# A change to a kernel

A Trainium2 kernel in raw Bass. Each change is traced through the code before it is run; then its result is given, and at the end why.

## The inputs

From the reference program:

~~~python
kernel_name = 'mk_cond_seq_d2_seqx_r8_93f5f1'
~~~

The reference program's inputs, by name, type and shape:

~~~text
x: float32 [32, 128, 128]
cond_2048: float32 [32, 256]
mask_BxS_ik0: int32 [32, 128]
mask_BxSx1_fk1: float32 [32, 128, 1]
L0_cond_norm_scale: float32 [128]
L0_cond_norm_bias: float32 [128]
L0_cond_Wq: float32 [128, 128]
L0_cond_bq: float32 [128]
L0_cond_Wk: float32 [128, 128]
L0_cond_bk: float32 [128]
L0_cond_Wv: float32 [128, 128]
L0_cond_bv: float32 [128]
L0_cond_film_emb_W: float32 [256, 256]
L0_cond_film_emb_b: float32 [256]
L0_cond_film_norm_scale: float32 [128]
L0_cond_film_norm_bias: float32 [128]
L0_cond_film_out_W: float32 [128, 128]
L0_cond_film_out_b: float32 [128]
L1_cond_ln_w: float32 [128]
L1_cond_ln_b: float32 [128]
L1_cond_Wq: float32 [128, 128]
L1_cond_bq: float32 [128]
L1_cond_Wk: float32 [128, 128]
L1_cond_bk: float32 [128]
L1_cond_Wv: float32 [128, 128]
L1_cond_bv: float32 [128]
L1_cond_W_emb: float32 [256, 256]
L1_cond_b_emb: float32 [256]
L1_cond_ln2_w: float32 [128]
L1_cond_ln2_b: float32 [128]
L1_cond_W_out: float32 [128, 128]
L1_cond_b_out: float32 [128]
~~~

## The kernel

This version passes the check below.

~~~python
from contextlib import ExitStack
import concourse.bass as bass
from concourse import mybir
F32 = mybir.dt.float32
F16 = mybir.dt.float16
BF16 = mybir.dt.bfloat16
I32 = mybir.dt.int32
ALU = mybir.AluOpType
ACT = mybir.ActivationFunctionType
AX = mybir.AxisListType
NSEQ, T, D, E = 32, 128, 128, 256
HEADS = (16, 8)
G = 4
SPL = NSEQ // G
NSTEP = 2 * SPL
EPS = 1e-5
Q, K, V, O = range(4)
NV = 10
V_G1, V_B1, V_BS, V_BT, V_G2, V_B2 = range(4, NV)
def cond_attention(nc, x, cond, mask0, mask1, vectors, weights, emb_w, out):
    ctx = ExitStack()
    with ctx:
        def sb(name, shape, dt=F32):
            return ctx.enter_context(nc.sbuf_tensor(name, shape, dt))
        def two(name, shape, dt=F32):
            return [sb(f"{name}{p}", shape, dt) for p in (0, 1)]
        def sem(name):
            return ctx.enter_context(nc.semaphore(name))
        ident = sb("ident", [128, 128])
        ident16 = sb("ident16", [128, 128], F16)
        ones = sb("ones", [128, 512])
        ones16 = sb("ones16", [2, 128], F16)
        head_of = [sb(f"head_of{l}", [128, HEADS[l]]) for l in (0, 1)]
        same_head = [sb(f"same_head{l}", [128, 128]) for l in (0, 1)]
        spread = [sb(f"spread{l}", [G * HEADS[l], 512], F16) for l in (0, 1)]
        neg_half = sb("neg_half", [128, G])
        w_raw = sb("w_raw", [128, 2, 4, 128])
        w_gain = sb("w_gain", [128, 2, 3, 128])
        w_hi = sb("w_hi", [128, 2, 3, 128], F16)
        w_lo = sb("w_lo", [128, 2, 3, 128], F16)
        w_emb = sb("w_emb", [128, 2, 2, 256])
        vec_rows = sb("vec_rows", [2 * NV, 128])
        vec_cols = sb("vec_cols", [128, 2 * NV])
        bias_row = sb("bias_row", [1, 2, 512])
        shift_rep = sb("shift_rep", [128, 2, 4])
        bias_hi = sb("bias_hi", [4, 2, 512], F16)
        bias_part = sb("bias_part", [4, 2, 512], F16)
        bias2 = sb("bias2", [4, 2, 4, 128], F16)
        k_rows = sb("k_rows", [4, 2, 128], F16)
        plus_minus = sb("plus_minus", [4, 1])
        ones_34 = sb("ones_34", [4, 1])
        mask_rows = sb("mask_rows", [4, NSTEP * G * T], BF16)
        bq_col = sb("bq_col", [128, 2])
        cond_sb = sb("cond_sb", [NSEQ, E])
        cond_half = sb("cond_half", [NSEQ, E])
        cond_tanh = sb("cond_tanh", [NSEQ, E])
        cond_silu = sb("cond_silu", [NSEQ, E])
        cond_t = sb("cond_t", [128, 2, NSEQ])
        mask0_i = sb("mask0_i", [NSEQ, T], I32)
        mask1_f = sb("mask1_f", [NSEQ, T])
        valid_raw = sb("valid_raw", [NSEQ, T])
        n_valid = sb("n_valid", [NSEQ, 3])
        valid0 = sb("valid0", [NSEQ, T])
        mterm1 = sb("mterm1", [NSEQ, T])
        mparts = sb("mparts", [NSEQ, 4, T], BF16)
        ones_rows = sb("ones_rows", [2 * NSEQ, 2, T], BF16)
        valid = sb("valid", [128, 2 * NSEQ])
        film_1s = sb("film_1s", [128, 2 * NSEQ])
        film_2s = sb("film_2s", [128, 2 * NSEQ])
        film_3s = sb("film_3s", [128, 2 * NSEQ])
        film_a = sb("film_a", [128, 2 * NSEQ])
        film_b = sb("film_b", [128, 2 * NSEQ])
        xs = sb("xs", [128, NSTEP * G, 128])
        x_now = two("x_now", [128, G, 128])
        x_sums = two("x_sums", [128, G, 6])
        x_stat = two("x_stat", [128, G, 2])
        x_adj = two("x_adj", [128, 2, G])
        x_rstd = two("x_rstd", [128, G])
        xn = two("xn", [128, G, 128])
        xh_t = two("xh_t", [128, 512], F16)
        xl_t = two("xl_t", [128, 512], F16)
        q_nmax = two("q_nmax", [128, G * 16], F16)
        q_nmax_t = two("q_nmax_t", [64, 128], F16)
        eq_t = two("eq_t", [128, 512])
        k_nmax = two("k_nmax", [128, G])
        ek_t = two("ek_t", [128, 512])
        k_sum = two("k_sum", [128, G])
        k_rsum = two("k_rsum", [128, G])
        ekn_t = two("ekn_t", [128, 512])
        ek = two("ek", [128, 512])
        v_sb = two("v_sb", [128, 512])
        attn = [two(f"attn{l}_", [128, G, 128 + HEADS[l]]) for l in (0, 1)]
        q_rsum = two("q_rsum", [128, G, 16])
        y_sb = two("y_sb", [128, 512])
        y_sums = two("y_sums", [128, G, 6])
        y_stat = two("y_stat", [128, G, 2])
        y_adj = two("y_adj", [128, 2, G])
        y_rstd = two("y_rstd", [128, G])
        yn = two("yn", [128, G, 128])
        u_t = two("u_t", [128, 512])
        tanh_t = two("tanh_t", [128, 512])
        h_t = two("h_t", [128, 512])
        b_xt, b_q, b_k, b_v, b_kv, b_out = (
            ctx.enter_context(nc.psum_tensor("b_" + n, [128, 512], F32)) for n in ("xt", "q", "k", "v", "kv", "out"))
        b_y = ctx.enter_context(nc.psum_tensor("b_y", [128, G, 256], F32))
        x_loaded = [sem(f"x_loaded{i}") for i in (0, 1)]
        x_in = [sem(f"x_in{i}") for i in (0, 1)]
        x_now_in = [sem(f"x_now_in{i}") for i in (0, 1)]
        w_in = [sem(f"w_in{l}") for l in (0, 1)]
        vec_in, emb_in, cond_in, mask_in, brow_in, mrow_in = (
            sem(n) for n in ("vec_in", "emb_in", "cond_in", "mask_in", "brow_in", "mrow_in"))
        setup = ("ones ident shapes0 shapes1 pool_link mask_parts mask_ones ones16 "
                 "cond_half cols cond_tanh cond_silu cond_cols film valid0 valid_cols dve_link "
                 "cols_ps valid_ps cond_ps film_ps")
        R = {n: sem("r_" + n) for n in setup.split()}
        RL = {n: [sem(f"r_{n}{l}") for l in (0, 1)]
              for n in "w_gain w_hi w_lo shift bias_ps bq biases".split()}
        names = ("xsums xstat xadj xrstd xnorm xt xh xl qm qmax qmaxt qmaxT qc eq k kmax kexp krsum ekn ekt ek "
                 "v vs kv at y qrsum ynorm ysums ystat yadj yrstd z zt u th h out res dout")
        S = {n: sem("s_" + n) for n in names.split()}
        def wait(eng, name, value):
            if isinstance(value, int) and value <= 0:
                return
            eng.wait_ge(S[name], value)
        def wait_apart(eng, *pairs):
            on_register = [(name, eng.lower_val(value)) for name, value in pairs
                           if not isinstance(value, int)]
            for name, value in pairs:
                if isinstance(value, int):
                    wait(eng, name, value)
            if on_register:
                eng.wait_ge(R["ones"], 1)
            for name, value in on_register:
                eng.wait_ge(S[name], value)
        def bodies(eng, body, extra):
            def single(t, extra=None):
                body(t, t // 2, t % 2, *[(s // SPL if 0 <= s < NSTEP else None) for s in (t + 1, t, t - 1, t - 2, t - 3, t - 4)],
                     extra=extra or (lambda t, point: None))
            def loop(first, end, layer):
                with eng.Fori(0, (end - first) // 2) as pair:
                    for j in (0, 1):
                        body(pair * 2 + (first + j), pair + first // 2, j, *[layer] * 6)
            for t in range(4):
                single(t, extra)
            loop(4, SPL, 0)
            for t in range(SPL, NSTEP + 4):
                single(t)
        def cols(t, n):
            return bass.ds(t * n, n)
        def one(i):
            return slice(i * 128, (i + 1) * 128)
        def flat(ap):
            return ap.rearrange("p b d -> p (b d)")
        def by_seq(ap):
            return ap.rearrange("p (b d) -> p b d", b=G)
        block = ctx.enter_context(nc.Block())
        @block.sync
        def _(sp):
            def group(array, g):
                return array[cols(g, G)].rearrange("b t d -> t b d")
            def for_residual(g, p):
                sp.dma_start(xs[:, cols(g, G), :], group(x, g)).then_inc(x_in[p], 16)
            sp.dma_start(x_now[0][:, :, :], group(x, 0)).then_inc(x_now_in[0], 16)
            sp.dma_start(w_raw[:, 0], weights[:, 0]).then_inc(w_in[0], 16)
            sp.dma_start(bias_row[0:1], vectors[:, 0:4, :].rearrange("l v d -> l (v d)").unsqueeze(0)
                         ).then_inc(brow_in, 16)
            sp.dma_start(x_now[1][:, :, :], group(x, 1)).then_inc(x_now_in[1], 16)
            sp.dma_start(cond_sb[:, :], cond).then_inc(cond_in, 16)
            sp.wait_ge(R["mask_ones"], 1)
            for j in (0, 1):
                sp.dma_start(mask_rows[j:j + 1, :], ones_rows[:, j, :]).then_inc(mrow_in, 16)
            sp.wait_ge(R["mask_parts"], 1)
            for l in (0, 1):
                for j in (0, 1):
                    sp.dma_start(mask_rows[2 + j:3 + j, l * NSEQ * T:(l + 1) * NSEQ * T], mparts[:, 2 * l + j, :]
                                 ).then_inc(mrow_in, 16)
            sp.dma_start(w_raw[:, 1], weights[:, 1]).then_inc(w_in[1], 16)
            sp.dma_start(w_emb[:, :, :, :], emb_w).then_inc(emb_in, 16)
            def next_input(s, p, src, *written):
                wait_apart(sp, ("xsums", s - 1), ("xnorm", s - 1), *written)
                sp.dma_start(x_now[p][:, :, :], src).then_inc(x_loaded[p], 16)
            with sp.Fori(0, SPL // 2 - 1) as pair:
                for j in (0, 1):
                    s = pair * 2 + (2 + j)
                    next_input(s, j, group(x, s))
                    for_residual(s - 2, j)
            for g in (SPL - 2, SPL - 1):
                for_residual(g, g % 2)
            with sp.Fori(0, SPL // 2) as pair:
                for j in (0, 1):
                    s = pair * 2 + (SPL + j)
                    next_input(s, j, xs[:, cols(s, G), :], ("res", pair * 2 + (1 + j)))
            with sp.Fori(0, SPL // 2) as pair:
                for j in (0, 1):
                    wait_apart(sp, ("res", pair * 2 + (SPL + 1 + j)))
                    sp.dma_start(group(out, pair * 2 + j), xs[:, cols(pair * 2 + (SPL + j), G), :]).then_inc(S["dout"], 16)
            sp.wait_ge(S["dout"], 16 * SPL)
        @block.gpsimd
        def _(pool):
            made = [0]
            def step(ins):
                made[0] += 1
                ins.then_inc(R["pool_link"], 1)
                pool.wait_ge(R["pool_link"], made[0])
            nc.gpsimd.memset(ones[:], 1.0).then_inc(R["ones"], 1)
            pool.wait_ge(R["ones"], 1)
            nc.gpsimd.memset(neg_half[:], -0.5)
            step(nc.gpsimd.affine_select(out=ident[:], in_=ones[:, 0:128], pattern=[[-1, 128]], base=0,
                                         channel_multiplier=1, compare_op=ALU.is_equal, fill=0.0))
            nc.gpsimd.tensor_copy(ident16[:], ident[:]).then_inc(R["ident"], 1)
            def shapes(l):
                h, dh = HEADS[l], 128 // HEADS[l]
                step(nc.gpsimd.affine_select(out=head_of[l][:], in_=ones[:, 0:h], pattern=[[-dh, h]], base=0,
                                             channel_multiplier=1, compare_op=ALU.is_ge, fill=0.0))
                step(nc.gpsimd.affine_select(out=head_of[l][:], in_=head_of[l][:], pattern=[[dh, h]], base=dh - 1,
                                             channel_multiplier=-1, compare_op=ALU.is_ge, fill=0.0))
                step(nc.gpsimd.affine_select(out=spread[l][:], in_=ones[0:G * h, :], pattern=[[1, 512]], base=0,
                                             channel_multiplier=-dh, compare_op=ALU.is_ge, fill=0.0))
                step(nc.gpsimd.affine_select(out=spread[l][:], in_=spread[l][:], pattern=[[-1, 512]], base=dh - 1,
                                             channel_multiplier=dh, compare_op=ALU.is_ge, fill=0.0))
                step(nc.gpsimd.tensor_copy(same_head[l][:, :].rearrange("c (h e) -> c h e", h=h),
                                           head_of[l][:, :].unsqueeze(2).broadcast_to([128, h, dh])))
                step(nc.gpsimd.tensor_copy(attn[l][0][:, :, 128:128 + h],
                                           head_of[l][:, :].unsqueeze(1).broadcast_to([128, G, h])))
                nc.gpsimd.tensor_copy(attn[l][1][:, :, 128:128 + h],
                                      head_of[l][:, :].unsqueeze(1).broadcast_to([128, G, h])
                                      ).then_inc(R[f"shapes{l}"], 1)
            def rstd(name, adj, rstd_, s):
                wait(pool, name + "adj", s + 1)
                nc.gpsimd.tensor_tensor(rstd_[:, :], adj[:, 1, :], neg_half[:, :], ALU.pow).then_inc(
                    S[name + "rstd"], 1)
            def norm(name, src, adj, rstd_, dst, s, done, *free):
                wait_apart(pool, (name + "rstd", s + 1), *free)
                for i in range(G):
                    last = nc.gpsimd.tensor_scalar(dst[:, i, :], src[:, i, :], adj[:, 0, i:i + 1], rstd_[:, i:i + 1],
                                                   ALU.add, ALU.mult)
                last.then_inc(S[done], 1)
            rstd("x", x_adj[0], x_rstd[0], 0)
            norm("x", x_now[0], x_adj[0], x_rstd[0], xn[0], 0, "xnorm")
            shapes(0)
            def body(t, m, p, n, a, b, c, d, e, extra=lambda t, point: None):
                q = 1 - p
                if n is not None:
                    rstd("x", x_adj[q], x_rstd[q], t + 1)
                    norm("x", x_now[q], x_adj[q], x_rstd[q], xn[q], t + 1, "xnorm", ("xt", t))
                if c is not None:
                    rstd("y", y_adj[p], y_rstd[p], t - 2)
                    norm("y", by_seq(y_sb[p][:, :]), y_adj[p], y_rstd[p], yn[p], t - 2, "z",
                         ("zt", t - 3))
                if a is not None:
                    wait_apart(pool, ("krsum", t + 1), ("ekt", t - 1))
                    for i in range(G):
                        last = nc.gpsimd.tensor_scalar(ekn_t[p][:, one(i)], ek_t[p][:, one(i)],
                                                       k_rsum[p][:, i:i + 1], 1.0, ALU.mult, ALU.mult)
                    last.then_inc(S["ekn"], 1)
                extra(t, 0)
            bodies(pool, body, lambda t, point: shapes(1) if t == 0 else None)
        @block.vector
        def _(dve):
            made = [0]
            def step(ins):
                made[0] += 1
                ins.then_inc(R["dve_link"], 1)
                dve.wait_ge(R["dve_link"], made[0])
            def sums_of(name, src, sums, which=range(G)):
                for i in which:
                    last = nc.vector.bn_stats(sums[:, i, :], src(i))
                if i == G - 1:
                    last.then_inc(S[name + "sums"], 1)
            def stats_of(name, sums, stat, s, *free):
                wait_apart(dve, (name + "sums", s + 1), *free)
                for i in range(G):
                    last = nc.vector.bn_aggr(stat[:, i, :], sums[:, i, :])
                last.then_inc(S[name + "stat"], 1)
            def vec(l, v):
                return vec_cols[:, l * NV + v:l * NV + v + 1]
            def weights_of(l):
                dve.wait_ge(R["ones"], 1)
                dve.wait_ge(w_in[l], 16)
                nc.vector.tensor_scalar(w_gain[:, l], w_raw[:, l, 0:3], vec(l, V_G1), 1.0, ALU.mult,
                                        ALU.mult).then_inc(RL["w_gain"][l], 1)
                nc.vector.tensor_scalar(shift_rep[:, l, :], ones[:, 0:4], vec(l, V_B1), 1.0, ALU.mult,
                                        ALU.mult).then_inc(RL["shift"][l], 1)
            def low_parts(l):
                dve.wait_ge(RL["w_hi"][l], 1)
                nc.vector.tensor_tensor(w_lo[:, l], w_gain[:, l], w_hi[:, l], ALU.subtract).then_inc(RL["w_lo"][l], 1)
            def query_bias(l, ps_bq):
                dve.wait_ge(RL["bias_ps"][l], 1)
                nc.vector.tensor_tensor(bq_col[:, l:l + 1], ps_bq, vec(l, Q), ALU.add).then_inc(RL["bq"][l], 1)
            def biases_of(l, ps):
                dve.wait_ge(RL["bias_ps"][l], 1)
                step(nc.vector.tensor_copy(bias_hi[:, l], ps[0:4, :]))
                step(nc.vector.tensor_scalar(bias_part[:, l], bias_hi[:, l], plus_minus[:, 0:1], 1.0, ALU.mult,
                                             ALU.mult))
                step(nc.vector.scalar_tensor_tensor(out=bias2[:, l].rearrange("r n d -> r (n d)"), in0=ps[0:4, :],
                                                    scalar=ident[0:4, 1:2], in1=bias_part[:, l], op0=ALU.mult,
                                                    op1=ALU.add))
                nc.vector.tensor_scalar(k_rows[:, l], bias2[:, l, K], ones_34[:, 0:1], 1.0, ALU.add, ALU.mult
                                        ).then_inc(RL["biases"][l], 1)
            nc.vector.memset(ones16[:, :], 1.0).then_inc(R["ones16"], 1)
            nc.vector.memset(ones_rows[:, :, :], 1.0).then_inc(R["mask_ones"], 1)
            nc.vector.memset(mparts[:, 1, :], 0.0)
            dve.wait_ge(R["cols_ps"], 1)
            nc.vector.tensor_copy(vec_cols[:, :], b_xt[:, 0:2 * NV]).then_inc(R["cols"], 1)
            dve.wait_ge(R["cols"], 1)
            weights_of(0)
            def first_stats(s):
                dve.wait_ge(x_now_in[s], 16)
                sums_of("x", lambda i: x_now[s][:, i, :], x_sums[s])
                stats_of("x", x_sums[s], x_stat[s], s)
            first_stats(0)
            dve.wait_ge(mask_in, 32)
            nc.vector.tensor_scalar(mparts[:, 0, :], mask0_i[:, :], 1, -3.0e38, ALU.is_equal, ALU.mult)
            nc.vector.tensor_scalar(mterm1[:, :], mask1_f[:, :], -1.0, 1.0, ALU.mult, ALU.add)
            step(nc.vector.tensor_scalar(valid_raw[:, :], mask0_i[:, :], 1, 1.0, ALU.not_equal, ALU.mult))
            nc.vector.tensor_scalar(mparts[:, 2, :], mterm1[:, :], -999424.0, 1.0, ALU.mult, ALU.mult)
            nc.vector.tensor_scalar(mparts[:, 3, :], mterm1[:, :], -576.0, 1.0, ALU.mult,
                                    ALU.mult).then_inc(R["mask_parts"], 1)
            step(nc.vector.tensor_reduce(n_valid[:, 0:1], valid_raw[:, :], AX.X, ALU.add))
            low_parts(0)
            step(nc.vector.reciprocal(n_valid[:, 1:2], n_valid[:, 0:1]))
            step(nc.vector.tensor_scalar(n_valid[:, 2:3], n_valid[:, 1:2], 0.0, 1.0, ALU.mult, ALU.mult))
            nc.vector.tensor_scalar(valid0[:, :], valid_raw[:, :], n_valid[:, 2:3], None, ALU.add
                                    ).then_inc(R["valid0"], 1)
            dve.wait_ge(R["ident"], 1)
            nc.vector.tensor_tensor(ones_34[:, :], ident[0:4, 2:3], ident[0:4, 3:4], ALU.add)
            step(nc.vector.tensor_tensor(plus_minus[:, :], ident[0:4, 0:1], ident[0:4, 1:2], ALU.subtract))
            biases_of(0, b_q)
            query_bias(0, b_v[:, 0:1])
            def extra_setup(t, point):
                if (t, point) == (0, 0):
                    first_stats(1)
                    dve.wait_ge(R["valid_ps"], 1)
                    nc.vector.tensor_copy(valid[:, :], b_kv[:, 0:2 * NSEQ]).then_inc(R["valid_cols"], 1)
                    dve.wait_ge(cond_in, 16)
                    nc.vector.tensor_scalar(cond_half[:, :], cond_sb[:, :], 0.5, 1.0, ALU.mult, ALU.mult
                                            ).then_inc(R["cond_half"], 1)
                    weights_of(1)
                elif (t, point) == (0, 1):
                    dve.wait_ge(R["cond_tanh"], 1)
                    nc.vector.scalar_tensor_tensor(out=cond_silu[:, :], in0=cond_tanh[:, :], scalar=1.0,
                                                   in1=cond_half[:, :], op0=ALU.add, op1=ALU.mult
                                                   ).then_inc(R["cond_silu"], 1)
                    low_parts(1)
                elif (t, point) == (0, 2):
                    dve.wait_ge(R["cond_ps"], 1)
                    nc.vector.tensor_copy(cond_t[:, :, :], b_out[:, 0:64].rearrange("c (k b) -> c k b", k=2)
                                          ).then_inc(R["cond_cols"], 1)
                elif (t, point) == (1, 2):
                    film_columns(0)
                elif (t, point) == (2, 1):
                    film_columns(1)
                elif (t, point) == (2, 2):
                    query_bias(1, b_kv[:, 0:1])
                elif (t, point) == (3, 1):
                    biases_of(1, b_out)
            def film_columns(l):
                dve.wait_ge(R["film_ps"], 1)
                film = slice(l * NSEQ, (l + 1) * NSEQ)
                sc, sh = b_out[:, 128 + l * 64:160 + l * 64], b_out[:, 160 + l * 64:192 + l * 64]
                step(nc.vector.tensor_scalar(film_1s[:, film], sc, vec(l, V_BS), 1.0, ALU.add, ALU.add))
                nc.vector.tensor_scalar(film_a[:, film], film_1s[:, film], vec(l, V_G2), 0.5, ALU.mult, ALU.mult)
                step(nc.vector.tensor_scalar(film_2s[:, film], film_1s[:, film], vec(l, V_B2), 1.0,
                                             ALU.mult, ALU.mult))
                step(nc.vector.scalar_tensor_tensor(out=film_3s[:, film], in0=sh, scalar=vec(l, V_BT),
                                                    in1=film_2s[:, film], op0=ALU.add, op1=ALU.add))
                nc.vector.tensor_scalar(film_b[:, film], film_3s[:, film], 0.5, 1.0, ALU.mult, ALU.mult
                                        ).then_inc(R["film"], 1)
            def body(t, m, p, n, a, b, c, d, e, extra=lambda t, point: None):
                q = 1 - p
                later = not isinstance(t, int) or t + 2 < NSTEP
                if a is not None:
                    wait(dve, "xh", t + 1)
                    wait(dve, "qc", t - 1)
                    nc.vector.tensor_tensor(xl_t[p][:, :], b_xt[:, :], xh_t[p][:, :], ALU.subtract
                                            ).then_inc(S["xl"], 1)
                extra(t, 0)
                if b is not None:
                    wait(dve, "kv", t)
                    wait(dve, "y", t - 2)
                    nc.vector.tensor_tensor(attn[b][q][:, :, 0:128], by_seq(b_kv[:, :]),
                                            same_head[b][:, :].unsqueeze(1).broadcast_to([128, G, 128]),
                                            ALU.mult).then_inc(S["at"], 1)
                if a is not None:
                    wait(dve, "k", t + 1)
                    wait(dve, "kexp", t - 1)
                    nc.vector.tensor_reduce(k_nmax[p][:, :], by_seq(b_k[:, :]), AX.X, ALU.max, negate=True
                                            ).then_inc(S["kmax"], 1)
                if a is not None:
                    h = HEADS[a]
                    wait(dve, "qm", t + 1)
                    nc.vector.tensor_reduce(q_nmax[p][:, 0:G * h], b_q[:, :].rearrange("t (g e) -> t g e", g=G * h),
                                            AX.X, ALU.max, negate=True).then_inc(S["qmax"], 1)
                if e is not None:
                    wait(dve, "th", t - 3)
                    nc.vector.scalar_tensor_tensor(out=h_t[p][:, :], in0=tanh_t[p][:, :], scalar=1.0,
                                                   in1=u_t[p][:, :], op0=ALU.add, op1=ALU.mult).then_inc(S["h"], 1)
                if later:
                    dve.wait_ge(x_loaded[p], (m + 1) * 16)
                    sums_of("x", lambda i: x_now[p][:, i, :], x_sums[p], (0, 1))
                if a is not None:
                    wait(dve, "kexp", t + 1)
                    wait(dve, "ekn", t - 1)
                    nc.vector.reciprocal(k_rsum[p][:, :], k_sum[p][:, :]).then_inc(S["krsum"], 1)
                if later:
                    sums_of("x", lambda i: x_now[p][:, i, :], x_sums[p], (2, 3))
                extra(t, 1)
                if b is not None:
                    hb = HEADS[b]
                    wait(dve, "y", t)
                    nc.vector.reciprocal(q_rsum[q][:, :, 0:hb], b_y[:, :, 128:128 + hb]).then_inc(S["qrsum"], 1)
                if later:
                    stats_of("x", x_sums[p], x_stat[p], t + 2, ("xadj", t + 1))
                if b is not None:
                    wait(dve, "qrsum", t)
                    wait(dve, "z", t - 2)
                    nc.vector.tensor_tensor(
                        y_sb[q][:, :].rearrange("t (b h e) -> t b h e", b=G, h=hb),
                        b_y[:, :, 0:128].rearrange("t b (h e) -> t b h e", h=hb),
                        q_rsum[q][:, :, 0:hb].unsqueeze(3).broadcast_to([128, G, hb, 128 // hb]),
                        ALU.mult).then_inc(S["ynorm"], 1)
                if e is not None:
                    wait(dve, "out", t - 3)
                    if e == 0:
                        dve.wait_ge(x_in[p], (m - 1) * 16)
                    nc.vector.tensor_tensor(flat(xs[:, cols(t + (SPL - 4 if e == 0 else -4), G), :]), b_out[:, :],
                                            flat(xs[:, cols(t - 4, G), :]), ALU.add).then_inc(S["res"], 1)
                if b is not None:
                    wait(dve, "ynorm", t)
                    sums_of("y", lambda i: y_sb[q][:, one(i)], y_sums[q])
                    stats_of("y", y_sums[q], y_stat[q], t - 1, ("yadj", t - 2))
                extra(t, 2)
            bodies(dve, body, extra_setup)
        @block.scalar
        def _(act):
            act.dma_start(vec_rows[:, :], vectors.rearrange("l v d -> (l v) d")).then_inc(vec_in, 16)
            act.dma_start(mask0_i[:, :], mask0).then_inc(mask_in, 16)
            act.dma_start(mask1_f[:, :], mask1.rearrange("b t one -> b (t one)")).then_inc(mask_in, 16)
            def adjust(name, stat, adj, s):
                wait(act, name + "stat", s + 1)
                nc.scalar.activation(adj[:, 1, :], stat[:, :, 1], ACT.Copy, bias=EPS)
                nc.scalar.activation(adj[:, 0, :], stat[:, :, 0], ACT.Copy, scale=-1.0).then_inc(S[name + "adj"], 1)
            def high_parts(l):
                act.wait_ge(RL["w_gain"][l], 1)
                nc.scalar.copy(w_hi[:, l], w_gain[:, l]).then_inc(RL["w_hi"][l], 1)
            high_parts(0)
            adjust("x", x_stat[0], x_adj[0], 0)
            def extra_setup(t, point):
                if (t, point) == (0, 0):
                    adjust("x", x_stat[1], x_adj[1], 1)
                    act.wait_ge(R["cond_half"], 1)
                    nc.scalar.activation(cond_tanh[:, :], cond_half[:, :], ACT.Tanh).then_inc(R["cond_tanh"], 1)
                    high_parts(1)
                elif (t, point) == (0, 1):
                    act.wait_ge(R["valid_cols"], 1)
                elif (t, point) == (3, 0):
                    act.wait_ge(R["film"], 2)
            def body(t, m, p, n, a, b, c, d, e, extra=lambda t, point: None):
                q = 1 - p
                if b is not None:
                    wait(act, "ekt", t)
                    wait(act, "kv", t - 2)
                    nc.scalar.copy(ek[q][:, :], b_k[:, :]).then_inc(S["ek"], 1)
                if a is not None:
                    wait(act, "xt", t + 1)
                    wait(act, "qc", t - 1)
                    nc.scalar.copy(xh_t[p][:, :], b_xt[:, :]).then_inc(S["xh"], 1)
                if c is not None:
                    adjust("y", y_stat[p], y_adj[p], t - 2)
                extra(t, 0)
                if b is not None:
                    wait(act, "qc", t)
                    wait(act, "y", t - 2)
                    nc.scalar.activation(eq_t[q][:, :], b_q[:, :], ACT.Exp, bias=bq_col[:, b:b + 1]
                                         ).then_inc(S["eq"], 1)
                if d is not None:
                    wait(act, "zt", t - 2)
                    for i in range(G):
                        col = (t - 3) * G + i
                        last = nc.scalar.activation(u_t[q][:, one(i)], b_v[:, one(i)],
                                                    ACT.Identity, bias=film_b[:, bass.ds(col, 1)],
                                                    scale=film_a[:, bass.ds(col, 1)])
                    last.then_inc(S["u"], 1)
                if a is not None:
                    wait(act, "kmax", t + 1)
                    wait(act, "ekn", t - 1)
                    for i in range(G):
                        last = nc.scalar.activation(ek_t[p][:, one(i)], b_k[:, one(i)],
                                                    ACT.Exp, bias=k_nmax[p][:, i:i + 1],
                                                    accum_out=k_sum[p][:, i:i + 1])
                    last.then_inc(S["kexp"], 1)
                if a is not None:
                    h = HEADS[a]
                    wait(act, "qmaxt", t + 1)
                    nc.scalar.copy(q_nmax_t[p][0:G * h, :], b_q[0:G * h, 0:64].bitcast(F16)).then_inc(S["qmaxT"], 1)
                extra(t, 1)
                if a is not None:
                    wait(act, "v", t + 1)
                    wait(act, "kv", t - 1)
                    for i in range(G):
                        last = nc.scalar.activation(v_sb[p][:, one(i)], b_v[:, one(i)],
                                                    ACT.Copy, scale=valid[:, bass.ds(t * G + i, 1)])
                    last.then_inc(S["vs"], 1)
                if not isinstance(t, int) or t + 2 < NSTEP:
                    adjust("x", x_stat[p], x_adj[p], t + 2)
                if d is not None:
                    wait(act, "u", t - 2)
                    nc.scalar.activation(tanh_t[q][:, :], u_t[q][:, :], ACT.Tanh).then_inc(S["th"], 1)
                extra(t, 2)
            bodies(act, body, extra_setup)
        @block.tensor
        def _(pe):
            mm = nc.tensor.matmul
            def bias_products(l, ps, ps_bq):
                pe.wait_ge(brow_in, 16)
                pe.wait_ge(w_in[l], 16)
                pe.wait_ge(RL["shift"][l], 1)
                mm(ps[0:4, :], ones[0:1, 0:4], bias_row[0:1, l], start=True, stop=False)
                mm(ps[0:4, 0:384], shift_rep[:, l, :], w_raw[:, l, 0:3].rearrange("c n d -> c (n d)"),
                   start=False, stop=True)
                mm(ps_bq, w_raw[:, l, Q], shift_rep[:, l, 0:1], start=True, stop=True).then_inc(RL["bias_ps"][l], 1)
            pe.wait_ge(R["ident"], 1)
            pe.wait_ge(vec_in, 16)
            nc.tensor.transpose(b_xt[:, 0:2 * NV], vec_rows[:, :], ident[0:2 * NV, 0:2 * NV]).then_inc(R["cols_ps"], 1)
            bias_products(0, b_q, b_v[:, 0:1])
            def extra_setup(t, point):
                if (t, point) == (0, 0):
                    pe.wait_ge(R["valid0"], 1)
                    nc.tensor.transpose(b_kv[:, 0:32], valid0[:, :], ident[0:32, 0:32])
                    nc.tensor.transpose(b_kv[:, 32:64], mask1_f[:, :], ident[0:32, 0:32]).then_inc(R["valid_ps"], 1)
                    pe.wait_ge(RL["biases"][0], 1)
                    pe.wait_ge(RL["bq"][0], 1)
                    pe.wait_ge(RL["w_lo"][0], 1)
                    pe.wait_ge(R["ones16"], 1)
                    pe.wait_ge(mrow_in, 96)
                elif (t, point) == (0, 1):
                    pe.wait_ge(R["shapes0"], 1)
                elif (t, point) == (0, 2):
                    pe.wait_ge(R["cond_silu"], 1)
                    for k in (0, 1):
                        last = nc.tensor.transpose(b_out[:, 32 * k:32 + 32 * k], cond_silu[:, 128 * k:128 * k + 128],
                                                   ident[0:32, 0:32])
                    last.then_inc(R["cond_ps"], 1)
                    pe.wait_ge(R["valid_cols"], 1)
                elif (t, point) == (1, 3):
                    pe.wait_ge(R["cond_cols"], 1)
                    pe.wait_ge(emb_in, 16)
                    for l in (0, 1):
                        for part in (0, 1):
                            o = 128 + l * 64 + part * 32
                            for k in (0, 1):
                                last = mm(b_out[:, o:o + 32], w_emb[:, l, k, part * 128:part * 128 + 128],
                                          cond_t[:, k, :], start=(k == 0), stop=(k == 1))
                    last.then_inc(R["film_ps"], 1)
                elif (t, point) == (2, 3):
                    pe.wait_ge(R["film"], 2)
                    wait(pe, "at", 2)
                    bias_products(1, b_out, b_kv[:, 0:1])
                elif (t, point) == (2, 2):
                    pe.wait_ge(RL["bq"][1], 1)
                elif (t, point) == (3, 2):
                    pe.wait_ge(RL["biases"][1], 1)
                    pe.wait_ge(RL["w_lo"][1], 1)
                    pe.wait_ge(R["shapes1"], 1)
            def add_bias(ps, l, n, stop=False):
                mm(by_seq(ps[:, :]), ones16[:, :], bias2[0:2, l, n].unsqueeze(1).broadcast_to([2, G, 128]),
                   start=True, stop=stop)
            def input_transposes(s, p):
                wait(pe, "xnorm", s + 1)
                for i in range(G):
                    last = nc.tensor.transpose(b_xt[:, one(i)], xn[p][:, i, :], ident[:, :])
                last.then_inc(S["xt"], 1)
            def body(t, m, p, n, a, b, c, d, e, extra=lambda t, point: None):
                q = 1 - p
                if a is not None:
                    h = HEADS[a]
                    wh, wl = w_hi[:, a], w_lo[:, a]
                if b is not None:
                    wait(pe, "ek", t)
                    wait(pe, "vs", t)
                    wait(pe, "at", t - 1)
                    for i in range(G):
                        l, r = (v_sb[q], ek[q]) if b == 0 else (ek[q], v_sb[q])
                        last = mm(b_kv[:, one(i)], l[:, one(i)], r[:, one(i)], start=True, stop=True)
                    last.then_inc(S["kv"], 1)
                extra(t, 0)
                if a is not None:
                    wait(pe, "xh", t + 1)
                    wait(pe, "ek", t)
                    mm(b_k[:, :], k_rows[:, a], mask_rows[:, cols(t, G * T)], start=True, stop=False)
                    mm(b_k[:, :], wh[:, K], xh_t[p][:, :], start=False, stop=False)
                    mm(b_k[:, :], wl[:, K], xh_t[p][:, :], start=False, stop=False)
                    wait(pe, "xl", t + 1)
                    mm(b_k[:, :], wh[:, K], xl_t[p][:, :], start=False, stop=True).then_inc(S["k"], 1)
                if a is not None:
                    wait(pe, "eq", t)
                    add_bias(b_q, a, Q)
                    for i in range(G):
                        last = mm(b_q[:, one(i)], xh_t[p][:, one(i)], wh[:, Q], start=False, stop=(i == G - 1))
                    last.then_inc(S["qm"], 1)
                if b is not None:
                    w = 128 + HEADS[b]
                    wait(pe, "at", t)
                    wait(pe, "eq", t)
                    wait(pe, "ynorm", t - 1)
                    for i in range(G):
                        last = mm(b_y[:, i, 0:w], eq_t[q][:, one(i)], attn[b][q][:, i, :],
                                  start=True, stop=True)
                    last.then_inc(S["y"], 1)
                if a is not None:
                    wait_apart(pe, ("qmax", t + 1))
                    nc.tensor.transpose(b_q[0:G * h, 0:64].bitcast(F16), q_nmax[p][:, 0:G * h], ident16[:, :]
                                        ).then_inc(S["qmaxt"], 1)
                if a is not None:
                    wait(pe, "u", t - 2)
                    add_bias(b_v, a, V)
                    for i in range(G):
                        mm(b_v[:, one(i)], xh_t[p][:, one(i)], wh[:, V], start=False, stop=False)
                        mm(b_v[:, one(i)], xh_t[p][:, one(i)], wl[:, V], start=False, stop=False)
                        last = mm(b_v[:, one(i)], xl_t[p][:, one(i)], wh[:, V], start=False, stop=(i == G - 1))
                    last.then_inc(S["v"], 1)
                if e is not None:
                    wait(pe, "h", t - 3)
                    add_bias(b_out, e, O)
                    for i in range(G):
                        last = mm(b_out[:, one(i)], h_t[p][:, one(i)], w_raw[:, e, O], start=False, stop=(i == G - 1))
                    last.then_inc(S["out"], 1)
                if n is not None:
                    wait(pe, "xl", t + 1)
                    input_transposes(t + 1, q)
                extra(t, 3)
                if a is not None:
                    wait(pe, "ekn", t + 1)
                    wait(pe, "kexp", t + 1)
                    for i in range(G):
                        last = nc.tensor.transpose(b_k[:, one(i)], ekn_t[p][:, one(i)], ident[:, :])
                    last.then_inc(S["ekt"], 1)
                if c is not None:
                    wait(pe, "z", t - 1)
                    wait(pe, "vs", t + 1 if a is not None else NSTEP)
                    if a is None:
                        wait(pe, "u", t - 2)
                    for i in range(G):
                        last = nc.tensor.transpose(b_v[:, one(i)], yn[p][:, i, :], ident[:, :])
                    last.then_inc(S["zt"], 1)
                extra(t, 1)
                if a is not None:
                    wait(pe, "qmaxT", t + 1)
                    mm(b_q[:, :], wh[:, Q], xh_t[p][:, :], start=True, stop=False)
                    mm(b_q[:, :], wl[:, Q], xh_t[p][:, :], start=False, stop=False)
                    mm(b_q[:, :], wh[:, Q], xl_t[p][:, :], start=False, stop=False)
                    for i in range(G):
                        last = mm(b_q[:, one(i)], spread[a][:, one(i)], q_nmax_t[p][0:G * h, :], start=False,
                                  stop=(i == G - 1))
                    last.then_inc(S["qc"], 1)
                extra(t, 2)
            pe.wait_ge(R["cols"], 1)
            input_transposes(0, 0)
            bodies(pe, body, extra_setup)
_VECTORS = [["bq", "bk", "bv", "film_out_b", "norm_scale", "norm_bias", "film_emb_b", "film_norm_scale",
             "film_norm_bias"],
            ["bq", "bk", "bv", "b_out", "ln_w", "ln_b", "b_emb", "ln2_w", "ln2_b"]]
_WEIGHTS = [["Wq", "Wk", "Wv", "film_out_W"], ["Wq", "Wk", "Wv", "W_out"]]
_EMB = ["film_emb_W", "W_emb"]
def kernel(**inputs):
    import numpy as _np
    import concourse.bacc as _bacc
    from concourse.bass_utils import run_bass_kernel_spmd as _run
    def of(l, name):
        return _np.asarray(inputs[f"L{l}_cond_{name}"])
    given = {
        "x": inputs["x"],
        "cond": inputs["cond_2048"],
        "mask0": inputs["mask_BxS_ik0"],
        "mask1": inputs["mask_BxSx1_fk1"],
        "vectors": _np.stack([_np.concatenate([of(l, n) for n in _VECTORS[l]]).reshape(NV, D) for l in (0, 1)]),
        "weights": _np.stack([_np.stack([of(l, n) for n in _WEIGHTS[l]], 1) for l in (0, 1)], 1),
        "emb_w": _np.stack([of(l, _EMB[l]).reshape(2, 128, 2 * D).transpose(1, 0, 2) for l in (0, 1)], 1),
    }
    nc = _bacc.Bacc("TRN2", target_bir_lowering=False, num_devices=1)
    arrays, aps = {}, {}
    for name, value in given.items():
        a = _np.ascontiguousarray(value)
        arrays[f"in_{name}_dram"] = a
        aps[name] = nc.dram_tensor(f"in_{name}_dram", a.shape, mybir.dt.from_np(a.dtype), kind="ExternalInput").ap()
    out = nc.dram_tensor("out_0_dram", (NSEQ, T, D), F32, kind="ExternalOutput").ap()
    cond_attention(nc, aps["x"], aps["cond"], aps["mask0"], aps["mask1"], aps["vectors"], aps["weights"],
                   aps["emb_w"], out)
    r = _run(nc, [arrays], core_ids=[0])
    return r.results[0]["out_0_dram"]
~~~

## The check

Each version is built for the chip and then run in the instruction-level simulator with its race detector on. The run must end, and the outputs must be finite and agree with the reference within bounds. A version can fail by a data race, a semaphore race, a deadlock, NaN or inf, wrong values, a read of memory that it has not written, or a refusal by the build. The simulator fills memory that was never written with NaN and refuses most reads of bytes that still belong to an earlier tile. The race detector takes semaphore waits and drains, with what follows from them, as order. Queue order serves between TensorE's matmuls and transposes, except in the row-tile case below; on another engine it does not order a compute instruction's write after an earlier compute instruction's read, whatever the distance. It also counts as data races, when nothing orders them, two engines on one PSUM bank and 32-partition quadrant, reads included; two matmuls from different row tiles of one tiling mode into one bank and quadrant; and two Pool instructions in which different Q7 cores both read or both write the same 16 partitions, the cores being counted from each operand's start partition. A wait on an engine's compute instruction covers its earlier compute instructions. Most reads of SBUF or PSUM bytes last written under another tensor's name are refused, padding included.

## Change 1, to the kernel above

~~~diff
--- before.py
+++ after.py
@@ -14,6 +14,7 @@
 SPL = NSEQ // G
 NSTEP = 2 * SPL
 EPS = 1e-5
+WARM_UP = 2
 Q, K, V, O = range(4)
 NV = 10
 V_G1, V_B1, V_BS, V_BT, V_G2, V_B2 = range(4, NV)
@@ -44,6 +45,7 @@
         bias_row = sb("bias_row", [1, 2, 512])
         shift_rep = sb("shift_rep", [128, 2, 4])
         bias_hi = sb("bias_hi", [4, 2, 512], F16)
+        bias_rows = sb("bias_rows", [4, 512])
         bias_part = sb("bias_part", [4, 2, 512], F16)
         bias2 = sb("bias2", [4, 2, 4, 128], F16)
         k_rows = sb("k_rows", [4, 2, 128], F16)
@@ -111,10 +113,10 @@
             sem(n) for n in ("vec_in", "emb_in", "cond_in", "mask_in", "brow_in", "mrow_in"))
         setup = ("ones ident shapes0 shapes1 pool_link mask_parts mask_ones ones16 "
                  "cond_half cols cond_tanh cond_silu cond_cols film valid0 valid_cols dve_link "
-                 "cols_ps valid_ps cond_ps film_ps")
+                 "bias_copied cols_ps valid_ps cond_ps film_ps")
         R = {n: sem("r_" + n) for n in setup.split()}
         RL = {n: [sem(f"r_{n}{l}") for l in (0, 1)]
-              for n in "w_gain w_hi w_lo shift bias_ps bq biases".split()}
+              for n in "w_gain w_hi w_lo shift bias_ps bq_ps bq biases".split()}
         names = ("xsums xstat xadj xrstd xnorm xt xh xl qm qmax qmaxt qmaxT qc eq k kmax kexp krsum ekn ekt ek "
                  "v vs kv at y qrsum ynorm ysums ystat yadj yrstd z zt u th h out res dout")
         S = {n: sem("s_" + n) for n in names.split()}
@@ -285,7 +287,7 @@
                 dve.wait_ge(RL["w_hi"][l], 1)
                 nc.vector.tensor_tensor(w_lo[:, l], w_gain[:, l], w_hi[:, l], ALU.subtract).then_inc(RL["w_lo"][l], 1)
             def query_bias(l, ps_bq):
-                dve.wait_ge(RL["bias_ps"][l], 1)
+                dve.wait_ge(RL["bq_ps"][l], 1)
                 nc.vector.tensor_tensor(bq_col[:, l:l + 1], ps_bq, vec(l, Q), ALU.add).then_inc(RL["bq"][l], 1)
             def biases_of(l, ps):
                 dve.wait_ge(RL["bias_ps"][l], 1)
@@ -350,10 +352,10 @@
                     film_columns(0)
                 elif (t, point) == (2, 1):
                     film_columns(1)
-                elif (t, point) == (2, 2):
-                    query_bias(1, b_kv[:, 0:1])
                 elif (t, point) == (3, 1):
-                    biases_of(1, b_out)
+                    dve.wait_ge(R["bias_copied"], 1)
+                    biases_of(1, bias_rows)
+                    query_bias(1, b_out[:, 0:1])
             def film_columns(l):
                 dve.wait_ge(R["film_ps"], 1)
                 film = slice(l * NSEQ, (l + 1) * NSEQ)
@@ -404,13 +406,13 @@
                     nc.vector.reciprocal(k_rsum[p][:, :], k_sum[p][:, :]).then_inc(S["krsum"], 1)
                 if later:
                     sums_of("x", lambda i: x_now[p][:, i, :], x_sums[p], (2, 3))
-                extra(t, 1)
                 if b is not None:
                     hb = HEADS[b]
                     wait(dve, "y", t)
                     nc.vector.reciprocal(q_rsum[q][:, :, 0:hb], b_y[:, :, 128:128 + hb]).then_inc(S["qrsum"], 1)
                 if later:
                     stats_of("x", x_sums[p], x_stat[p], t + 2, ("xadj", t + 1))
+                extra(t, 1)
                 if b is not None:
                     wait(dve, "qrsum", t)
                     wait(dve, "z", t - 2)
@@ -453,6 +455,9 @@
                     high_parts(1)
                 elif (t, point) == (0, 1):
                     act.wait_ge(R["valid_cols"], 1)
+                elif (t, point) == (2, 2):
+                    act.wait_ge(RL["bias_ps"][1], 1)
+                    nc.scalar.copy(bias_rows[:, :], b_kv[0:4, :]).then_inc(R["bias_copied"], 1)
                 elif (t, point) == (3, 0):
                     act.wait_ge(R["film"], 2)
             def body(t, m, p, n, a, b, c, d, e, extra=lambda t, point: None):
@@ -511,18 +516,23 @@
         @block.tensor
         def _(pe):
             mm = nc.tensor.matmul
-            def bias_products(l, ps, ps_bq):
+            def bias_products(l, ps):
                 pe.wait_ge(brow_in, 16)
                 pe.wait_ge(w_in[l], 16)
                 pe.wait_ge(RL["shift"][l], 1)
                 mm(ps[0:4, :], ones[0:1, 0:4], bias_row[0:1, l], start=True, stop=False)
                 mm(ps[0:4, 0:384], shift_rep[:, l, :], w_raw[:, l, 0:3].rearrange("c n d -> c (n d)"),
-                   start=False, stop=True)
-                mm(ps_bq, w_raw[:, l, Q], shift_rep[:, l, 0:1], start=True, stop=True).then_inc(RL["bias_ps"][l], 1)
+                   start=False, stop=True).then_inc(RL["bias_ps"][l], 1)
+            def query_shift_product(l, ps):
+                mm(ps, w_raw[:, l, Q], shift_rep[:, l, 0:1], start=True, stop=True).then_inc(RL["bq_ps"][l], 1)
+            pe.wait_ge(R["ones"], 1)
+            for _ in range(WARM_UP):
+                mm(b_k[:, :], ones[:, 0:128], ones[:, :], start=True, stop=True)
             pe.wait_ge(R["ident"], 1)
             pe.wait_ge(vec_in, 16)
             nc.tensor.transpose(b_xt[:, 0:2 * NV], vec_rows[:, :], ident[0:2 * NV, 0:2 * NV]).then_inc(R["cols_ps"], 1)
-            bias_products(0, b_q, b_v[:, 0:1])
+            bias_products(0, b_q)
+            query_shift_product(0, b_v[:, 0:1])
             def extra_setup(t, point):
                 if (t, point) == (0, 0):
                     pe.wait_ge(R["valid0"], 1)
@@ -553,12 +563,14 @@
                                           cond_t[:, k, :], start=(k == 0), stop=(k == 1))
                     last.then_inc(R["film_ps"], 1)
                 elif (t, point) == (2, 3):
+                    wait(pe, "at", 2)
+                    bias_products(1, b_kv)
+                elif (t, point) == (2, 2):
                     pe.wait_ge(R["film"], 2)
-                    wait(pe, "at", 2)
-                    bias_products(1, b_out, b_kv[:, 0:1])
-                elif (t, point) == (2, 2):
+                    query_shift_product(1, b_out[:, 0:1])
+                    pe.wait_ge(R["bias_copied"], 1)
+                elif (t, point) == (3, 2):
                     pe.wait_ge(RL["bq"][1], 1)
-                elif (t, point) == (3, 2):
                     pe.wait_ge(RL["biases"][1], 1)
                     pe.wait_ge(RL["w_lo"][1], 1)
                     pe.wait_ge(R["shapes1"], 1)
~~~

### Trace

1. The hunks in order.
 - `WARM_UP = 2` is a new constant.
 - `bias_rows` is a new SBUF tensor, [4, 512] F32.
 - New semaphores: `bias_copied`, and a `bq_ps` pair.
 - `query_bias` waits on `bq_ps[l]` in place of `bias_ps[l]`.
 - DVE `extra_setup`: the (2,2) arm goes. (3,1) waits `bias_copied`, runs `biases_of(1, bias_rows)`, then `query_bias(1, b_out[:, 0:1])`.
 - DVE body: `extra(t, 1)` moves below the `q_rsum` reciprocal and `stats_of("x")`.
 - ACT gains (2,2): wait `bias_ps[1]`, copy `b_kv[0:4, :]` to `bias_rows`.
 - PE: `bias_products` is split and `query_shift_product` is new. Two warm-up matmuls go into `b_k`.
 - PE `extra_setup`: (2,3) writes `b_kv`. (2,2) waits `film`, writes `b_out[:, 0:1]`, waits `bias_copied`. `bq[1]` is now awaited at (3,2).

2. Warm-up. `mm(b_k[:, :], ones[:, 0:128], ones[:, :], start=True, stop=True)` reads all of `ones`, which Pool's memset writes with `.then_inc(R["ones"], 1)`; `pe.wait_ge(R["ones"], 1)` stands before it. The output is 512 fp32, exactly one bank. Could the value 128 leak into keys? At t=0 the first key product into `b_k` has `start=True` over all 128 partitions and 512 columns, and the Trainium skill (PSUM) says such a matmul overwrites. No other engine touches `b_k` until `wait(dve, "k", 1)`. Closed.

3. Layer 0 split. `bias_ps[0]` now fires on the second `b_q` matmul. DVE `biases_of(0, b_q)` can read `b_q` while PE writes `b_v[:, 0:1]`, but those are different banks. `query_bias(0, b_v[:, 0:1])` waits `bq_ps[0]`, fired by that very matmul. PE's next writes to `b_q` and `b_v` follow the (0,0) waits on `biases[0]` and `bq[0]`. Closed.

4. PE at (2,3): may `b_kv` be overwritten? At t=2 `kv` goes from 1 to 2, and DVE's read of that product is the `attn` multiply, which brings `at` to 2. `wait(pe, "at", 2)` precedes `bias_products(1, b_kv)`. The older `valid` copy is covered by `valid_cols`, awaited at PE (0,2). The first matmul writes rows 0:4, columns 0:512 with start, and the second adds on 0:384, so ACT's whole [4, 512] read is of written bytes. Its inputs are covered by `brow_in`, `w_in[1]` and `shift[1]`, the last fired from DVE (0,0).

5. ACT at (2,2): `act.wait_ge(RL["bias_ps"][1], 1)`, then the copy. `bias_ps[1]` rides on the second matmul, and a wait on an instruction covers PE's earlier ones. Could PE overwrite `b_kv` at t=3 during the copy? PE's (2,2) ends with `pe.wait_ge(R["bias_copied"], 1)`, and the t=3 `kv` matmuls follow. DVE's next `b_kv` read needs `kv` 3, so no two engines meet in the bank. The operands (PSUM source, SBUF fp32 destination, partition 0) are legal for ScalarE.

6. PE at (2,2): `query_shift_product(1, b_out[:, 0:1])` sits after `film` reaches 2. Are all `b_out` readers finished? `film_columns(0)` at (1,2) and `film_columns(1)` at (2,1) read columns 128:256; each increment is on the last instruction of its call, after `step` waits that cover the PSUM reads, so 2 means both are done. The `cond_t` copy of 0:64 was covered by `cond_cols` at (1,3). The matmul's start clears bits, not data, and nothing later accumulates on the film columns. Weights and shift were awaited at (2,3), earlier on PE.

7. DVE at (3,1): `bias_copied` 1 orders ACT's write of `bias_rows` before all reads. In `biases_of(1, bias_rows)` the fp32 values equal the old PSUM ones, so `bias_hi`, `bias_part` and `bias2` keep their formulas. The `scalar_tensor_tensor` now has two SBUF inputs, both starting at partition 0, as does the `ident[0:4, 1:2]` scalar: same quadrant, so the Trainium skill's (VectorE) two-input hang condition is not met. `query_bias` waits `bq_ps[1]`, fired at PE (2,2). The next `b_out` writer is the t=4 output product, after PE's (3,2) wait on `bq[1]`. Closed.

8. Consumers of layer 1 data. PE uses `bias2` and `k_rows` of layer 1 from t=8, after the (3,2) waits on `biases[1]`. ACT reads `bq_col[:, 1:2]` first at t=9 behind `wait(act, "qc", 9)`; PE issued that qc after its `bq[1]` wait. Ordered.

9. Does moving `extra(t, 1)` close a cycle?
 - t=0: the move puts `wait xadj 1` before `cond_silu`. ACT does that adjust in its preamble. `b` is None, so no `y` wait. PE awaits `cond_silu` only at (0,2).
 - t=2: before `film_columns(1)` DVE needs `y` 2 and `xadj` 3. PE issues that y before (2,3); ACT made `xadj` 3 at t=0. So `film` reaches 2 and PE (2,2) proceeds.
 - t=3: `y` 3 is issued mid-body by PE and `xadj` 4 came at ACT t=1. `bias_copied` and `bq_ps[1]` came at t=2. PE waits for the results only at the end of t=3.
 - t=4 onward, through t=19: the extras do nothing, and the remaining instruction order is unchanged.

10. Does the new wait of PE on ACT at t=2 close a cycle? ACT before (2,2) needs `v` 3 (PE mid-body), `kv` 1 and `xstat` 5. DVE produces `xstat` 5 in `stats_of` at t=2, which needs `x_loaded[0]` at 32. SP loads s=4 after `xsums` 3 and `xnorm` 3; DVE made the first at t=0, Pool the second at t=1. `bias_ps[1]` comes from PE (2,3), which needs only `at` 2. None depends on a PE instruction after (2,2). No cycle.

11. DVE links across the moved point. `q_rsum` is written before the extra and read after `wait(dve, "qrsum", t)`. `cond_half` is ordered through ACT's `cond_tanh`. `low_parts(1)` still waits `w_hi[1]`. Each new semaphore gets one increment from one instruction, with every wait at 1: no semaphore race.

12. Resources. Semaphores: 14 DMA, 22 in `R`, 16 in `RL`, 40 in `S`, so 92 of the 256 on the core, of which some are reserved. PSUM stays at 8 banks. SBUF grows by 2 KiB on roughly 160 KiB, with about 208 KiB usable.

13. Weighing: no fault was met. The riskiest new access is ACT's read of `b_kv[0:4, :]` between PE's bias product and the t=3 `kv` matmuls. It is closed before by `act.wait_ge(RL["bias_ps"][1], 1)` and after by `pe.wait_ge(R["bias_copied"], 1)`. The second risk, `b_out[:, 0:1]`, is closed by `film` 2 and by `bq[1]` at (3,2). The forecast is a pass.

Verdict before the run: it passes the check (chance of passing: 93 in 100).

### Result

The version passed the check.

## Why change 1 passed

A near version failed with a data race:

~~~text
PsumBankConflict: PSUM bank conflict (core 0): DVE READ(b_out) and the earlier PE WRITE(b_out) both use PSUM bank 5, partitions 0-31, and nothing orders them: the earlier instruction is PE instruction #144 and engine DVE is only synchronized with PE instructions through #123.
Prior Instruction I-2219 :  PE Matmult out=[dt.float32@b_out_set+256:[[512, 128], [1, 1]]] in=[dt.float32@shift_rep_set+4:[[8, 128], [1, 1]], dt.float32@w_raw_set+512:[[1024, 128], [1, 128]]] start_tensor_calc=True stop_tensor_calc=True tile_size=(128, 128) tile_position=(0, 0)  update:S[r_bias_ps1]++1
[cut]
~~~

From that version to this one (the hunks that bear on the fault; 4 others are left out):

~~~diff
--- before.py
+++ after.py
@@ -356,5 +356,5 @@
                     dve.wait_ge(R["bias_copied"], 1)
                     biases_of(1, bias_rows)
-                    query_bias(1, b_out[:, 256:257])
+                    query_bias(1, b_out[:, 0:1])
             def film_columns(l):
                 dve.wait_ge(R["film_ps"], 1)
@@ -523,6 +523,7 @@
                 mm(ps[0:4, :], ones[0:1, 0:4], bias_row[0:1, l], start=True, stop=False)
                 mm(ps[0:4, 0:384], shift_rep[:, l, :], w_raw[:, l, 0:3].rearrange("c n d -> c (n d)"),
-                   start=False, stop=True)
-                mm(ps_bq, w_raw[:, l, Q], shift_rep[:, l, 0:1], start=True, stop=True).then_inc(RL["bias_ps"][l], 1)
+                   start=False, stop=True).then_inc(RL["bias_ps"][l], 1)
+            def query_shift_product(l, ps):
+                mm(ps, w_raw[:, l, Q], shift_rep[:, l, 0:1], start=True, stop=True).then_inc(RL["bq_ps"][l], 1)
             pe.wait_ge(R["ones"], 1)
             for _ in range(WARM_UP):
@@ -563,9 +565,10 @@
                 elif (t, point) == (2, 3):
                     wait(pe, "at", 2)
-                    bias_products(1, b_kv, b_out[:, 256:257])
+                    bias_products(1, b_kv)
                 elif (t, point) == (2, 2):
+                    pe.wait_ge(R["film"], 2)
+                    query_shift_product(1, b_out[:, 0:1])
                     pe.wait_ge(R["bias_copied"], 1)
                 elif (t, point) == (3, 2):
-                    pe.wait_ge(R["film"], 2)
                     pe.wait_ge(RL["bq"][1], 1)
                     pe.wait_ge(RL["biases"][1], 1)
~~~

The place most easily broken is the PSUM bank of `b_out`, into which PE puts layer 1's query-shift product while DVE's `film_columns` may still be reading columns 128 to 255. On PE, the extra at point 3 comes before the one at point 2. Here `pe.wait_ge(R["film"], 2)` stands directly before `query_shift_product(1, b_out[:, 0:1])`. `film` reaches 2 only when DVE finishes `film_columns(1)` at (2,1), and the wait covers its earlier reads.

The near version issued the product at (2,3) through `bias_products(1, b_kv, b_out[:, 256:257])`, behind `at` and the input waits inside `bias_products`, none of which covers `film_columns(1)`, and waited on `film` as late as (3,2). Its message names that write, `b_out_set+256` with `update:S[r_bias_ps1]++1`, and a DVE read of `b_out` unordered with it. The read is likely one in `film_columns(1)`; the message does not print it. Disjoint columns do not help: the check and the Trainium skill (PSUM) both forbid two engines on one bank and quadrant.

Splitting the product off, with its own `bq_ps`, lets `bias_ps[1]` release ACT's copy of `b_kv` before the film wait. That copy is closed by `bias_ps[1]` before it and by PE's wait on `bias_copied` after it.

The trace in hindsight. The forecast was right. Step 6 decided it: `film` at 2 covers both `film_columns` calls before PE writes `b_out[:, 0:1]`, exactly the order that the near version lacked. Steps 4 and 5 close the `b_kv` side. Step 10 says the bias product "needs only `at` 2"; false, since `bias_products` also waits on `brow_in` 16, `w_in[1]` 16 and `shift[1]` 1. Those come from SP's early loads and DVE's (0,0), so no cycle follows. Step 12's "roughly 160 KiB" is nearer 152 KiB by the printed shapes, well under the limit; its 92 semaphores and 8 banks recount correctly. The pass settles the doubts about the moved `extra(t, 1)` and about PE waiting on ACT, in the simulator; chip behaviour is not run.

To carry over. When a setup product moves into another PSUM bank, list every other engine's pending reads and writes anywhere in that bank and quadrant, and check that the waits covering all of them precede the product's write in the engine's real issue order, not in the order of the extra points' numbers.
